# A change to a kernel

A Trainium2 kernel in raw Bass for eight cores. Each change is traced through the code before it is run; then its result is given, and at the end why.

## The inputs

The reference program's inputs, by name, type and shape, before any split over the cores:

~~~text
x: float32 [16, 512, 384]
adj: float32 [16, 512, 512]
L0_gnn_Wq: float32 [384, 384]
L0_gnn_Wk: float32 [384, 384]
L0_gnn_Wv: float32 [384, 384]
L0_gnn_bv: float32 [384]
L0_gnn_Wo: float32 [384, 384]
L0_gnn_bo: float32 [384]
L1_gnn_Wq: float32 [384, 384]
L1_gnn_bq: float32 [384]
L1_gnn_Wk: float32 [384, 384]
L1_gnn_bk: float32 [384]
L1_gnn_Wv: float32 [384, 384]
L1_gnn_bv: float32 [384]
L1_gnn_beta: float32 []
~~~

## The kernel

This version passes the check below. Parts that the changes do not touch are left out, as marked.

~~~python
from contextlib import ExitStack
from concourse import mybir
F32 = mybir.dt.float32
F32R = mybir.dt.float32r
ALU = mybir.AluOpType
ACT = mybir.ActivationFunctionType
P = 128
CORES = 8
ALL_GRAPHS = 16
B = ALL_GRAPHS // CORES
N, D, H = 512, 384, 12
HD = D // H
GH = P // HD
G = H // GH
C = N // P
HALF = N // 2
BLOCKS = 2 * G
WAVES = G * C
# ... lines 19 to 21 left out
WORK = 4
# ... lines 23 to 25 left out
DMA = 16
# ... lines 27 to 29 left out
PARTS = {"x": 1, "q": 1, "k": 2, "v": 2, "n": 1, "w": 1, "r": 1}
FREED_AFTER = {"t": 1, "x": 2, "q": 2, "k": 3, "v": 3, "n": 2, "r": 2, "w": 2}
FIRST_STEPS = [("q", 0), ("k", 0), 0, 1, 2, 3]
# ... lines 33 to 63 stand in the diff
    def __init__(self, layer, graph):
        self.layer, self.graph = layer, graph
    def before(self):
        return Unit(self.layer, self.graph - 1) if self.graph or not self.layer else Unit(0, B - 1)
LAST = Unit(1, B - 1)
class Signal:
    def __init__(self, sem, layer0=1, layer1=None):
        self.sem = sem
        self.per = (layer0, layer0 if layer1 is None else layer1)
    def at(self, unit, count):
        return unit.graph * self.per[unit.layer] + unit.layer * B * self.per[0] + count
    def begun(self, unit, count):
        return self.at(unit, count) > 0
def is_last(unit):
    return unit.layer == LAST.layer and unit.graph == LAST.graph
def place(t):
    wave = t // GH
# ... lines 81 to 87 stand in the diff
    return t - swaps_until(unit, t)
def two_layer_graph_attention(nc, x, x_turned, adj, wq0, wk0, wv0, bv0, wo0, bo0,
                              wq1, bq1, wk1, bk1, wv1, bv1, beta, out):
    with ExitStack() as ctx:
        def sb(name, shape, dt=F32):
            return ctx.enter_context(nc.sbuf_tensor(name, [P] + shape, dt))
        def signal(name, layer0=1, layer1=None):
            return Signal(ctx.enter_context(nc.semaphore(name)), layer0, layer1)
# ... lines 96 to 109 left out
        bias = sb("bias", [C, N])
        x_rows = sb("x_rows", [B, C, D])
        scratch = sb("scratch", [C, D])
        v_new = scratch
        out_rows = scratch
        spread = scratch[:].rearrange("p c d -> p (c d)").rearrange("p (g q) -> p g q", g=G)
        xT_hi = sb("xT_hi", [G, N], F32R)
        xT_lo = sb("xT_lo", [G, N], F32R)
# ... lines 118 to 132 stand in the diff
        var_eps = sb("var_eps", [C])
        rstd = sb("rstd", [C])
        ps_s = ctx.enter_context(nc.psum_tensor("ps_s", [P, GH, N], F32))
        ps_work = ctx.enter_context(nc.psum_tensor("ps_work", [P, WORK, N], F32))
# ... lines 137 to 142 left out
        w_pool_hi, w_pool_out = signal("w_pool_hi"), signal("w_pool_out")
# ... lines 144 to 147 left out
        xin_loaded = [signal(f"xin_loaded{i}") for i in range(B)]
        raw_loaded = signal("raw_loaded", 2 * DMA)
        scored = signal("scored", SLOTS_OF_UNIT)
        maxed = signal("maxed", SLOTS_OF_UNIT)
        expd = signal("expd", SLOTS_OF_UNIT)
# ... lines 153 to 159 stand in the diff
        spread_out = signal("spread_out", G, 0)
        bias_masked = signal("bias_masked", 0, C)
        bias_out = signal("bias_out", C)
        v_placed = signal("v_placed", G)
        att_hi_out, att_lo_out = signal("att_hi_out", G, 0), signal("att_lo_out", G, 0)
# ... lines 165 to 174 left out
        job_ready = {kind: signal(f"{kind}_ready", *counts) for kind, counts in per_job.items()}
        job_hi = {kind: signal(f"{kind}_hi_out", *per_job[kind]) for kind in "x"}
        job_out = {kind: signal(f"{kind}_out", *per_job[kind]) for kind in "qkvnr"}
        job_out |= {"w": summed, "x": signal("x_out", G, G)}
        def nodes(t, unit):
            return t[unit.graph].rearrange("(c p) d -> p c d", p=P)
        def features(t):
# ... lines 182 to 188 stand in the diff
        q_raw = wide(x_rows[:, 1].rearrange("p c d -> p (c d)")[:, 0:G * D])
        k_raw = wide(oT[:].rearrange("p g n -> p (g n)")[:, 0:G * D])
        one, rest, every = slice(0, P), slice(P, D), slice(0, D)
        q_scale = (float(D) ** -0.5, float(HD) ** -0.5)
# ... lines 193 to 196 left out
        def parts_of(i):
            _, m, columns, landed, factor = pieces[i]
# ... lines 199 to 205 left out
        def jobs_in(slot, own, post, nxt):
            whose_unit = {"own": own, "post": post, "next": nxt}
            return [(kind, whose_unit[whose], i, slot - start)
                    for kind, whose, i, start in SCHEDULES[own.layer, own.graph] if start <= slot < start + PARTS[kind]]
        def jobs_done(slot, own, post, nxt):
            return [(kind, unit, i) for kind, unit, i, part in jobs_in(slot, own, post, nxt)
                    if part == PARTS[kind] - 1]
# ... lines 213 to 223 stand in the diff
            taken, until, holder = {}, [0] * WORK, [None] * WORK
            def take(kind, unit, i, freed):
                seat = min(range(WORK), key=lambda n: until[n])
                taken[key(kind, unit, i)] = seat, holder[seat]
                until[seat], holder[seat] = freed, (kind, unit, i)
            for n, step in enumerate(first_steps()):
                if not isinstance(step, int):
                    take(*step, n - 100)
            slots_before = [0]
            def unit(own, post, nxt):
                for slot in range(SLOTS_OF_UNIT):
# ... lines 235 to 249 stand in the diff
        def coming(slot, own, nxt):
            unit, t = (own, slot + GH) if slot + GH < SLOTS_OF_UNIT else (nxt, slot + GH - SLOTS_OF_UNIT)
            return None if unit is None else (unit, t)
        seat_of = seats()
        def seat(kind, unit, i):
            return ps_work[:, seat_of[key(kind, unit, i)][0]]
        def seat_left(kind, unit, i):
            before = seat_of[key(kind, unit, i)][1]
            if before is None:
                return None
# ... lines 260 to 267 stand in the diff
            def load_weight(i):
                source, _, columns, landed, _ = pieces[i]
                sp.dma_start(landed[:, :, columns], features(source)[:, :, columns]).then_inc(w_loaded[i].sem, DMA)
            def load_raw_weight(i):
                if i > SECOND_PIECES:
                    sp.wait_ge(w_pool_out.sem, i - FIRST_PIECES)
                load_weight(i)
            def load_adj(unit, half):
                if bias_out.begun(unit, 2 * half):
                    sp.wait_ge(bias_out.sem, bias_out.at(unit, 2 * half))
                sp.dma_start(adj_raw, nodes(adj, unit)[:, 2 * half:2 * half + 2, :]).then_inc(raw_loaded.sem, DMA)
            def load_xin(graph):
                sp.dma_start(x_rows[:, graph], nodes(x, Unit(0, graph))).then_inc(xin_loaded[graph].sem, DMA)
            def store(unit):
# ... lines 282 to 299 stand in the diff
                if starting:
# ... lines 301 to 307 stand in the diff
                if switching:
                    sp.wait_ge(bias_out.sem, bias_out.at(own, C))
# ... lines 310 to 334 stand in the diff
            for t in range(G):
                sp.dma_start(xT_raw[:, t], x_turned[0, P * t:P * t + P]).then_inc(xT_loaded[t].sem, DMA)
            load_adj(first, 0)
            for i in (2, 3, 4):
                load_weight(i)
            sp.dma_start(bv_row[:, 0, :], bv0.partition_broadcast(P)).then_inc(setup_loaded.sem, DMA)
            sp.dma_start(bv_row[:, 1, :], bv1.partition_broadcast(P)).then_inc(setup_loaded.sem, DMA)
            sp.dma_start(bo_row[:], bo0.partition_broadcast(P)).then_inc(setup_loaded.sem, DMA)
            sp.dma_start(beta_col[:], beta.partition_broadcast(P)).then_inc(setup_loaded.sem, DMA)
            sp.dma_start(bq_col[:], bq1.rearrange("(g p) -> p g", p=P),
                         allow_slow_non_contiguous=True).then_inc(setup_loaded.sem, DMA)
            sp.dma_start(bk_col[:], bk1.rearrange("(g p) -> p g", p=P),
                         allow_slow_non_contiguous=True).then_inc(setup_loaded.sem, DMA)
# ... lines 348 to 351 left out
            sp.wait_ge(stored.sem, B * C * DMA)
        @block.gpsimd
        def _(pool):
# ... lines 355 to 381 left out
            def make_bias(unit, c):
                raw_rows, to = adj_raw[:, c % 2, :], bias[:, c, :]
                before, covered = unit.before(), GH * (WAVES - C + c + 1)
# ... lines 385 to 388 left out
                if unit.layer == 0:
                    pool.tensor_tensor(to, raw_rows, raw_rows, ALU.add).then_inc(bias_out.sem, 1)
                else:
                    pool.tensor_scalar(to, raw_rows, 0.0, MASKED, ALU.is_le, ALU.mult).then_inc(bias_masked.sem, 1)
            def att_lo_part(unit, g):
                pool.wait_ge(att_hi_out.sem, att_hi_out.at(unit, g + 1))
                pool.tensor_tensor(attT_lo[:, g, :], oT[:, g, :], attT_hi[:, g, :].bitcast(F32),
                                   ALU.subtract).then_inc(att_lo_out.sem, 1)
            def add_output_bias(unit):
                rows = x_rows[:, unit.graph]
                pool.wait_ge(xin_loaded[unit.graph].sem, DMA)
                pool.tensor_tensor(rows, rows, bo_row[:, None, :].to_broadcast([P, C, D]), ALU.add)\
                    .then_inc(bo_added.sem, 1)
            def add_residual(unit, chunks):
                rows = x_rows[:, unit.graph]
                for c in chunks:
                    pool.wait_ge(job_out["n"].sem, job_out["n"].at(unit, c + 1))
                    pool.tensor_tensor(rows[:, c, :], out_rows[:, c, :], rows[:, c, :], ALU.add)\
                        .then_inc(summed.sem, 1)
            def invert_deviation(unit, done, chunks):
                pool.wait_ge(var_out.sem, var_out.at(unit, done))
                pool.tensor_tensor(rstd[:, chunks], var_eps[:, chunks], pow_col[:, chunks], ALU.pow)\
                    .then_inc(rstd_out.sem, 1)
            def spread_inverse(unit, g):
# ... lines 413 to 427 stand in the diff
                switching = nxt is not None and nxt.layer != own.layer
                if post is None:
                    for c in range(2, C):
# ... lines 431 to 438 left out
                elif post.layer == 0:
                    pool.wait_ge(v_placed.sem, v_placed.at(own, G))
# ... lines 441 to 466 left out
            pool.affine_select(out=ident[:], in_=ident[:], compare_op=ALU.not_equal, fill=1.0, base=0,
                               pattern=[[-1, P]], channel_multiplier=1).then_inc(setup_pool.sem, 1)
            for c in range(2):
                make_bias(Unit(0, 0), c)
            split_weight(3)
            split_weight(4)
# ... lines 473 to 479 stand in the diff
        def _(pe):
            def products(ps, a, b, part, of):
                terms = [(s, m, t) for s, m in ((a[0], b[0]), (a[0], b[1]), (a[1], b[0])) for t in range(G)]
                size = -(-len(terms) // of)
                for k, (s, m, t) in enumerate(terms):
                    if k // size == part:
                        mm = pe.matmul(ps, s(t), m(t), start=(k == 0), stop=(k == len(terms) - 1))
                return mm
            def cols(tile, *at):
                lead, (a, b) = at[:-1], at[-1]
                return lambda t: tile[(slice(None), *lead, t, slice(a, b))]
            def first_query_product(ps_job):
# ... lines 492 to 498 left out
                for t in range(G):
                    pe.wait_ge(job_out["x"].sem, t + 1)
                    mm = pe.matmul(ps_job, w_hi[:, 0, t, 0:P], xT_lo[:, t, :], start=False, stop=(t == G - 1))
                return mm
            def job(kind, unit, i, part, ps_job):
                of = PARTS[kind]
                w, xT = (w_hi, w_lo), (xT_hi, xT_lo)
                if kind == "x":
                    if i == 0:
                        pe.wait_ge(normed.sem, normed.at(Unit(0, unit.graph), C))
                    for c in range(C):
                        mm = pe.transpose(ps_job[:, P * c:P * c + P], x_rows[:, unit.graph, c, P * i:P * i + P],
                                          ident[:])
                elif kind in "qk":
                    m = "qk".index(kind)
                    if kind == "q" and i == unit.layer == unit.graph == 0:
                        mm = first_query_product(ps_job)
                    else:
                        pe.wait_ge(job_out["x"].sem, job_out["x"].at(unit, G))
                        if unit.layer or i:
                            pe.wait_ge(w_pool_out.sem, 5 + m if unit.layer else 1 + m)
                        else:
                            pe.wait_ge(first_lo_out.sem, 1 + m)
                        mm = products(ps_job, [cols(t, m, (P * i, P * i + P)) for t in w],
                                      [cols(t, (0, N)) for t in xT], part, of)
                elif kind == "v":
                    if i == 0 and part == 0:
                        pe.wait_ge(job_out["x"].sem, job_out["x"].at(unit, G))
                        weights_split, count = (w_pool_out, 4) if unit.layer else (first_lo_out, 3)
                        pe.wait_ge(weights_split.sem, count)
                    mm = products(ps_job[:, 0:D], [cols(t, (P * i, P * i + P)) for t in xT],
# ... lines 530 to 536 stand in the diff
                    pe.wait_ge(spread_out.sem, spread_out.at(unit, i + 1))
                    for c in range(C):
                        mm = pe.transpose(ps_job[:, P * c:P * c + P], spread[:, i, P * c:P * c + P], ident[:])
                elif kind == "w":
                    if i == 0:
                        pe.wait_ge(w_pool_out.sem, 3)
                        pe.wait_ge(att_lo_out.sem, att_lo_out.at(unit, G))
                    mm = products(ps_job[:, 0:D], [cols(t, (P * i, P * i + P)) for t in (attT_hi, attT_lo)],
                                  [cols(t, (0, D)) for t in (wo_hi, wo_lo)], part, of)
                if part == of - 1:
                    mm.then_inc(job_ready[kind].sem, 1)
            def wait_for_seat(kind, unit, i):
                left = seat_left(kind, unit, i)
                if left is not None:
                    pe.wait_ge(*left)
# ... lines 552 to 555 left out
            def score(unit, wave):
                g, c = wave // C, wave % C
                if c == 0:
                    pe.wait_ge(job_out["q"].sem, job_out["q"].at(unit, g + 1))
                    pe.wait_ge(job_out["k"].sem, job_out["k"].at(unit, g + 1))
                for t in range(GH * wave, GH * wave + GH):
# ... lines 562 to 565 left out
                    pe.matmul(ps_s[:, t % GH, :], q_sb[rows, g, P * c:P * c + P], k_sb[rows, g, :], start=True,
                              stop=True, tile_position=(HD * h, 0)).then_inc(scored.sem, 1)
            def turn(unit, t):
                wait_for_seat("t", unit, t)
                pe.wait_ge(expd.sem, expd.at(unit, t + 1))
                to = seat("t", unit, t)
                for kc in range(C):
# ... lines 573 to 596 stand in the diff
                    if scoring is not None and slot % GH == 0:
# ... lines 598 to 607 stand in the diff
            for step in first_steps():
                if step == 0:
                    score(Unit(0, 0), 0)
                elif not isinstance(step, int):
# ... lines 612 to 619 stand in the diff
        def _(act):
            def split_weight(i):
                hi, _, landed, factor = parts_of(i)
                act.wait_ge(w_loaded[i].sem, DMA)
                act.activation(hi, landed, ACT.Copy, scale=factor).then_inc(first_hi_out.sem, 1)
            def job(kind, unit, i):
# ... lines 626 to 628 left out
                act.wait_ge(job_ready[kind].sem, job_ready[kind].at(unit, i + 1))
                if kind == "v":
                    if i == 0 and v_placed.begun(unit, 0):
                        act.wait_ge(v_placed.sem, v_placed.at(unit, 0))
# ... lines 633 to 635 left out
                        elif post.graph >= 0:
                            act.wait_ge(job_ready["r"].sem, job_ready["r"].at(post, G))
                    act.activation(v_new[:, i, :], ps_job[:, 0:D], ACT.Copy).then_inc(job_out["v"].sem, 1)
                    return
                if kind == "x":
                    act.activation(xT_hi[:, i, :], ps_job, ACT.Copy).then_inc(job_hi[kind].sem, 1)
                    return
                before, to, col = unit.before(), *{"q": (q_sb, bq_col), "k": (k_sb, bk_col)}[kind]
                if scored.begun(before, GH * C * (i + 1)):
                    act.wait_ge(scored.sem, scored.at(before, GH * C * (i + 1)))
                if unit.layer:
                    done = act.activation(to[:, i, :], ps_job, ACT.Identity, bias=col[:, i:i + 1])
                else:
                    done = act.activation(to[:, i, :], ps_job, ACT.Copy)
                done.then_inc(job_out[kind].sem, 1)
            def att_hi_part(unit, own, g):
                act.wait_ge(job_ready["k"].sem, job_ready["k"].at(own, G))
                act.wait_ge(job_out["r"].sem, job_out["r"].at(unit, g + 1))
                act.activation(attT_hi[:, g, :], oT[:, g, :], ACT.Copy).then_inc(att_hi_out.sem, 1)
            def exponentials(unit, t):
                b, _, _, c, h = place(t)
                if t % (2 * GH) == 0:
                    if inverted.begun(unit, b - RING + 1):
                        act.wait_ge(inverted.sem, inverted.at(unit, b - RING + 1))
                act.wait_ge(maxed.sem, maxed.at(unit, t + 1))
                act.activation(probs[:, t // GH % HELD, t % GH, :], minus_s[:, t // GH % HELD, t % GH, :], ACT.Exp,
# ... lines 662 to 683 stand in the diff
                        for todo in jobs_done(slot - 1, own, post, nxt):
# ... lines 685 to 695 stand in the diff
                    if scoring is not None:
                        exponentials(*scoring)
            split_weight(0)
            split_weight(1)
            for t in range(G):
                act.wait_ge(xT_loaded[t].sem, DMA)
                act.activation(xT_hi[:, t, :], xT_raw[:, t, :], ACT.Copy).then_inc(xT_first_hi.sem, 1)
# ... lines 703 to 707 left out
                    job(*step)
            act.wait_ge(first_lo_out.sem, 3)
# ... lines 710 to 716 stand in the diff
                dve.sem_inc(waits_carried.sem, 1)
            def split_weight(i):
# ... lines 719 to 726 left out
            def maxima(unit, t):
                b, g, half, c, h = place(t)
                if t % GH == 0 and g == 0:
                    dve.wait_ge(bias_out.sem, bias_out.at(unit, 2 * half + c + 1))
# ... lines 731 to 735 left out
            def invert(unit, b):
                g, half = b // 2, b % 2
                at = (slice(None), slice(2 * half, 2 * half + 2), slice(GH * g, GH * g + GH))
                dve.wait_ge(expd.sem, expd.at(unit, 2 * GH * (b + 1)))
                before = unit.before()
                if b == 0 and not before.layer and before.graph >= 0:
# ... lines 742 to 750 stand in the diff
                                         ALU.mult).then_inc(inverting.sem, 1)
                dve.wait_ge(inverting.sem, inverting.at(unit, 3 * b + 3))
# ... lines 753 to 763 stand in the diff
                dve.wait_ge(summed.sem, summed.at(unit, c + 1))
                dve.bn_stats(stats[:, c, :], x_rows[:, unit.graph, c, :]).then_inc(stats_out.sem, 1)
            def job(kind, unit, i):
                if kind in "vqk":
                    return
                ps_job = seat(kind, unit, i)
                if kind == "x":
                    dve.wait_ge(job_hi[kind].sem, job_hi[kind].at(unit, i + 1))
                    dve.tensor_tensor(xT_lo[:, i, :], ps_job, xT_hi[:, i, :].bitcast(F32),
                                      ALU.subtract).then_inc(job_out[kind].sem, 1)
                    return
                dve.wait_ge(job_ready[kind].sem, job_ready[kind].at(unit, i + 1))
                if kind == "n":
                    if i % 2 == 0:
                        dve.wait_ge(inverted.sem, inverted.at(unit, BLOCKS - 1 + i // 2))
                    if i == 0:
# ... lines 780 to 792 stand in the diff
                        dve.wait_ge(bo_added.sem, bo_added.at(unit, 1))
                    rows = x_rows[:, unit.graph, i, :]
                    dve.tensor_tensor(rows, ps_job[:, 0:D], rows, ALU.add).then_inc(summed.sem, 1)
                    row_stats(unit, i)
            def layer_norm_mean(unit, first, end):
                dve.wait_ge(stats_out.sem, stats_out.at(unit, end))
                carry_wait()
                for c in range(first, end):
                    dve.bn_aggr(mean_var[:, c, :], stats[:, c, :]).then_inc(mean_out.sem, 1)
                dve.wait_ge(mean_out.sem, mean_out.at(unit, end))
                dve.tensor_scalar(var_eps[:, first:end], mean_var[:, first:end, 1], LN_EPS, None, ALU.add)\
                    .then_inc(var_out.sem, 1)
            def layer_norm(unit, c, done=1):
                dve.wait_ge(rstd_out.sem, rstd_out.at(unit, done))
# ... lines 807 to 809 left out
            def add_last_residual(c):
                dve.wait_ge(job_out["n"].sem, job_out["n"].at(LAST, c + 1))
# ... lines 812 to 841 left out
            for t in range(G):
                dve.wait_ge(xT_first_hi.sem, t + 1)
                dve.tensor_tensor(xT_lo[:, t, :], xT_raw[:, t, :], xT_hi[:, t, :].bitcast(F32),
                                  ALU.subtract).then_inc(job_out["x"].sem, 1)
# ... lines 846 to 849 left out
                else:
                    job(*step)
# ... lines 852 to 865 stand in the diff
_INS = ["x", "x_turned", "adj", "L0_gnn_Wq", "L0_gnn_Wk", "L0_gnn_Wv", "L0_gnn_bv", "L0_gnn_Wo", "L0_gnn_bo",
        "L1_gnn_Wq", "L1_gnn_bq", "L1_gnn_Wk", "L1_gnn_bk", "L1_gnn_Wv", "L1_gnn_bv", "L1_gnn_beta"]
# ... lines 868 to 881 left out
        for core in range(CORES):
# ... lines 883 to 889 left out
~~~

## The check

Each version is built for the chip and then run in the instruction-level simulator with its race detector on. The run must end, and the outputs must be finite and agree with the reference within bounds. A version can fail by a data race, a semaphore race, a deadlock, NaN or inf, wrong values, a read of memory that it has not written, or a refusal by the build. The simulator fills memory that was never written with NaN and refuses most reads of bytes that still belong to an earlier tile.

## Change 1, to the kernel above

~~~diff
--- before.py
+++ after.py
@@ -33,31 +33,31 @@
 SCHEDULES = {
     (0, 0): [
         ("v", "own", 0, 0), ("v", "own", 1, 2), ("q", "own", 1, 4), ("v", "own", 2, 5), ("k", "own", 1, 7),
-        ("v", "own", 3, 8), ("q", "own", 2, 12), ("k", "own", 2, 15), ("q", "next", 0, 27), ("k", "next", 0, 30),
-        ("v", "next", 0, 31), ("v", "next", 1, 34), ("k", "next", 1, 40), ("q", "next", 1, 42),
-        ("v", "next", 2, 45), ("v", "next", 3, 45)],
+        ("v", "own", 3, 8), ("q", "own", 2, 13), ("k", "own", 2, 17), ("q", "next", 0, 25), ("k", "next", 0, 28),
+        ("v", "next", 0, 32), ("v", "next", 1, 35), ("v", "next", 2, 38), ("q", "next", 1, 40),
+        ("v", "next", 3, 42), ("k", "next", 1, 45)],
     (0, 1): [
-        ("r", "post", 0, 7), ("q", "own", 2, 8), ("r", "post", 1, 9), ("k", "own", 2, 10),
-        ("r", "post", 2, 11), ("w", "post", 0, 16), ("w", "post", 1, 16), ("w", "post", 2, 17),
-        ("w", "post", 3, 18), ("x", "next", 0, 27), ("x", "next", 1, 28), ("x", "next", 2, 29),
-        ("q", "next", 0, 32), ("k", "next", 0, 33), ("v", "next", 0, 35), ("v", "next", 1, 37),
-        ("v", "next", 2, 41), ("v", "next", 3, 41), ("q", "next", 1, 43), ("k", "next", 1, 45)],
+        ("q", "own", 2, 5), ("r", "post", 0, 9), ("r", "post", 1, 10), ("k", "own", 2, 11), ("r", "post", 2, 13),
+        ("w", "post", 0, 18), ("w", "post", 1, 20), ("w", "post", 2, 21),
+        ("w", "post", 3, 22), ("x", "next", 0, 31), ("x", "next", 1, 32), ("x", "next", 2, 33),
+        ("q", "next", 0, 34), ("k", "next", 0, 36), ("v", "next", 0, 38), ("v", "next", 1, 40),
+        ("v", "next", 2, 41), ("v", "next", 3, 43), ("q", "next", 1, 44), ("k", "next", 1, 45)],
     (1, 0): [
-        ("r", "post", 0, 7), ("r", "post", 1, 8), ("q", "own", 2, 9), ("k", "own", 2, 9), ("r", "post", 2, 12),
-        ("w", "post", 0, 16), ("w", "post", 1, 17), ("w", "post", 2, 18), ("w", "post", 3, 19),
-        ("x", "next", 0, 27), ("x", "next", 1, 28), ("x", "next", 2, 29), ("q", "next", 0, 32),
-        ("k", "next", 0, 32), ("v", "next", 0, 35), ("v", "next", 1, 36), ("v", "next", 2, 39),
-        ("q", "next", 1, 39), ("v", "next", 3, 42), ("k", "next", 1, 45)],
+        ("q", "own", 2, 5), ("r", "post", 0, 9), ("r", "post", 1, 10), ("k", "own", 2, 11), ("r", "post", 2, 13),
+        ("w", "post", 0, 18), ("w", "post", 1, 20), ("w", "post", 2, 21), ("w", "post", 3, 22),
+        ("x", "next", 0, 31), ("x", "next", 1, 32), ("x", "next", 2, 33), ("q", "next", 0, 34),
+        ("k", "next", 0, 36), ("v", "next", 0, 38), ("v", "next", 1, 40), ("v", "next", 2, 41),
+        ("v", "next", 3, 43), ("q", "next", 1, 44), ("k", "next", 1, 45)],
     (1, 1): [
-        ("n", "post", 0, 7), ("n", "post", 1, 8), ("n", "post", 2, 9), ("n", "post", 3, 11),
-        ("q", "own", 2, 14), ("k", "own", 2, 16), ("n", "own", 0, 46), ("n", "own", 1, 46)],
+        ("q", "own", 2, 5), ("k", "own", 2, 9), ("n", "post", 0, 14), ("n", "post", 1, 16), ("n", "post", 2, 18),
+        ("n", "post", 3, 20)],
 }
-SPLIT_ATTENDED = (12, 13, 14)
+SPLIT_ATTENDED = (14, 15, 16)
 BIAS_SLOTS = (36, 40, 44, 47)
-NORM_SLOT = (21, 14)
-NORMED_SLOT = (23, 24)
-WEIGH_AT = (5, 5, 5, 5)
-O_COPY_AT = 7
+NORM_SLOT = (25, 23)
+NORMED_SLOT = (27, 32)
+WEIGH_AT = (8, 10)
+O_COPY_AT = 12
 HEADS = ((2, 3, 0, 1), (0, 1, 2, 3))
 SWAPPED = 2
 class Unit:
@@ -81,7 +81,15 @@
     block, c = wave // 2, wave % 2
     return block, block // 2, block % 2, c, HEADS[c][t % GH]
 def swapped_on_dve(unit, t):
-    return t % GH < SWAPPED and not (is_last(unit) and t // (2 * GH) == BLOCKS - 1)
+    return t % GH < SWAPPED and moves(unit, t // (GH * C))
+def moves(unit, g):
+    return not (is_last(unit) and g == G - 1)
+def nth_group(unit, g):
+    return G * (B * unit.layer + unit.graph) + g
+def chunk_of(h, half, swapped):
+    return 2 * half + ((h < SWAPPED) if swapped else (h >= SWAPPED))
+def row_of(h, half):
+    return GH * half + (h + SWAPPED) % GH
 def swaps_until(unit, t):
     return sum(swapped_on_dve(unit, n) for n in range(t))
 def turns_until(unit, t):
@@ -118,15 +126,18 @@
         attT_hi, attT_lo = xT_hi, xT_lo
         q_sb = sb("q_sb", [G, N])
         k_sb = sb("k_sb", [G, N])
-        v_sb = sb("v_sb", [G, C, P])
+        v_sb = sb("v_sb", [G + 1, C, P])
         minus_s = sb("minus_s", [HELD, GH, N])
         probs = minus_s
-        probsT = sb("probsT", [2, C, 2, GH, C, HD])
-        swapped = sb("swapped", [2, C, 2 * SWAPPED, C, HD])
+        turned_probs = sb("turned_probs", [2, C, GH, 2, P])
+        moved_probs = sb("moved_probs", [C, 2 * GH, C, HD])
+        swapped = sb("swapped", [2, C, 2 * GH, C, HD])
+        late_probs = swapped[:, nth_group(LAST, G - 1) % 2].rearrange("p k r c q -> p (k r c q)")\
+            .rearrange("p (c h e q) -> p c h e q", c=C, h=GH, e=2)
         minus_max = sb("minus_max", [RING, 2, GH])
         sums = sb("sums", [RING, 2, GH])
         live_row = sb("live_row", [C, H])
-        rinv = sb("rinv", [C, H])
+        rinv = sb("rinv", [B, C, H])
         oT = sb("oT", [G, N])
         stats = sb("stats", [C, 6])
         mean_var = sb("mean_var", [C, 2])
@@ -153,7 +164,7 @@
         turned = signal("turned", SLOTS_OF_UNIT // 2)
         turned_out = signal("turned_out", SLOTS_OF_UNIT // 2)
         swap_out = signal("swap_out", SLOTS_OF_UNIT // 2)
-        moved = [signal(f"moved{i}", G * C * C * DMA) for i in range(2)]
+        moved = [signal(f"moved{i}") for i in range(2)]
         o_ready, o_out = signal("o_ready", BLOCKS), signal("o_out", BLOCKS)
         inverting = signal("inverting", 3 * BLOCKS, 0)
         inverted = signal("inverted", BLOCKS)
@@ -182,7 +193,7 @@
             return t.rearrange("(t p) n -> p t n", p=P)
         def wide(tile):
             return tile.rearrange("p (t n) -> p t n", t=G)
-        first_raw = probsT[:].rearrange("p b a e h c q -> p (b a e h c q)")
+        first_raw = turned_probs[:].rearrange("p b c h e q -> p (b c h e q)")
         xT_raw = wide(first_raw[:, 0:G * N])
         v_raw = wide(first_raw[:, G * N:G * N + G * D])
         xT_next_raw = wide(scratch[:].rearrange("p c d -> p (c d)"))
@@ -213,11 +224,11 @@
         def first_steps():
             return [step if step in range(GH) else (step[0], Unit(0, 0), step[1]) for step in FIRST_STEPS]
         def last_jobs():
-            return [("n", LAST, i) for i in range(C // 2, C)]
-        def weighed_at(slot, own, post):
-            if slot > 2 * GH:
-                return own, slot // (2 * GH) - 1
-            return None if post is None else (post, BLOCKS - 1)
+            return [("n", LAST, i) for i in range(C)]
+        def weighed_at(slot, own, post, at):
+            if slot >= GH * C:
+                return (own, slot // (GH * C) - 1) if slot % (GH * C) == at else None
+            return (post, G - 1) if post is not None and slot == at else None
         def key(kind, unit, i):
             return kind, unit.layer, unit.graph, i
         def seats():
@@ -235,15 +246,16 @@
                     now = slots_before[0] + slot
                     if not swapped_on_dve(own, slot):
                         take("t", own, slot, now + FREED_AFTER["t"])
-                    weighed = weighed_at(slot, own, post)
-                    if slot % (2 * GH) == WEIGH_AT[0] and weighed is not None:
+                    weighed = weighed_at(slot, own, post, WEIGH_AT[0])
+                    if weighed is not None:
                         take("o", *weighed, now - WEIGH_AT[0] + O_COPY_AT + 0.9)
                     for kind, its_unit, i, part in jobs_in(slot, own, post, nxt):
                         if part == 0:
                             take(kind, its_unit, i, now + FREED_AFTER[kind])
                 slots_before[0] += SLOTS_OF_UNIT
             units(unit)
-            take("o", LAST, BLOCKS - 1, slots_before[0] + 1)
+            for half in range(2):
+                take("o", LAST, G - 1 + half, slots_before[0] + 1 + half)
             for n, (kind, its_unit, i) in enumerate(last_jobs()):
                 take(kind, its_unit, i, slots_before[0] + 2 + n)
             return taken
@@ -260,8 +272,9 @@
             kind, unit, i = before
             if kind == "t":
                 return turned_out.sem, turned_out.at(unit, turns_until(unit, i + 1))
-            done = o_out if kind == "o" else job_out[kind]
-            return done.sem, done.at(unit, i + 1)
+            if kind == "o":
+                return o_out.sem, o_out.at(unit, min(2 * (i + 1), BLOCKS))
+            return job_out[kind].sem, job_out[kind].at(unit, i + 1)
         block = ctx.enter_context(nc.Block())
         @block.sync
         def _(sp):
@@ -282,18 +295,18 @@
                 for c in range(C):
                     sp.wait_ge(normed.sem, normed.at(unit, c + 1))
                     sp.dma_start(out[unit.graph, P * c:P * c + P], x_rows[:, unit.graph, c]).then_inc(stored.sem, DMA)
-            def move_block(unit, b):
-                if is_last(unit) and b == BLOCKS - 1:
+            def move_group(unit, g):
+                if not moves(unit, g):
                     return
-                sp.wait_ge(swap_out.sem, swap_out.at(unit, swaps_until(unit, 2 * GH * (b + 1))))
-                if o_ready.begun(unit, b - 1):
-                    sp.wait_ge(o_ready.sem, o_ready.at(unit, b - 1))
-                to = probsT[:, b % 2].rearrange("p a e h c q -> p a (e h c q)")
+                parity = nth_group(unit, g) % 2
+                sp.wait_ge(swap_out.sem, swap_out.at(unit, 2 * GH * (g + 1)))
+                if o_ready.begun(unit, 2 * g):
+                    sp.wait_ge(o_ready.sem, o_ready.at(unit, 2 * g))
                 for a in range(C):
                     for kq in range(C):
-                        sp.dma_start(to[HD * kq:HD * kq + HD, a, SWAPPED * P:3 * SWAPPED * P],
-                                     swapped[HD * a:HD * a + HD, b % 2, kq].rearrange("p h c q -> p (h c q)"))\
-                            .then_inc(moved[b % 2].sem, DMA)
+                        sp.dma_start(moved_probs[HD * kq:HD * kq + HD, a].rearrange("p r c q -> p (r c q)"),
+                                     swapped[HD * a:HD * a + HD, parity, kq].rearrange("p r c q -> p (r c q)"))\
+                            .then_inc(moved[parity].sem, DMA)
             def unit(own, post, nxt):
                 starting = post is None
                 switching = nxt is not None and nxt.layer != own.layer
@@ -301,7 +314,6 @@
                     sp.wait_ge(w_pool_out.sem, 1)
                     sp.wait_ge(first_lo_out.sem, 1)
                     load_weight(5)
-                move_block(own, 0)
                 if starting:
                     sp.wait_ge(v_placed.sem, v_placed.at(own, G))
                     sp.dma_start(xT_next_raw, features(x_turned[1])).then_inc(xT_next_loaded.sem, DMA)
@@ -310,25 +322,23 @@
                     load_raw_weight(6)
                 elif nxt is not None:
                     load_adj(nxt, 0)
-                move_block(own, 1)
+                if not starting:
+                    move_group(post, G - 1)
+                move_group(own, 0)
                 if starting:
                     sp.wait_ge(w_pool_out.sem, 3)
                     load_xin(1)
                 if switching:
                     load_raw_weight(7)
-                move_block(own, 2)
-                if switching:
                     load_raw_weight(8)
-                move_block(own, 3)
+                move_group(own, 1)
                 if post is not None and post.layer:
                     store(post)
-                if switching:
-                    sp.wait_ge(w_pool_out.sem, 6)
-                    load_adj(nxt, 0)
-                move_block(own, 4)
                 if nxt is not None:
+                    if switching:
+                        sp.wait_ge(w_pool_out.sem, 6)
+                        load_adj(nxt, 0)
                     load_adj(nxt, 1)
-                move_block(own, 5)
             first = Unit(0, 0)
             load_weight(0)
             load_weight(1)
@@ -413,15 +423,15 @@
                 pool.wait_ge(inverted.sem, inverted.at(unit, 2 * g + 2))
                 at = (slice(None), slice(None), slice(GH * g, GH * g + GH), None)
                 pool.tensor_tensor(spread[:, g].rearrange("p (c h d) -> p c h d", c=C, h=GH),
-                                   rinv[at].to_broadcast([P, C, GH, HD]), live_row[at].to_broadcast([P, C, GH, HD]),
+                                   rinv[:, unit.graph][at].to_broadcast([P, C, GH, HD]), live_row[at].to_broadcast([P, C, GH, HD]),
                                    ALU.mult).then_inc(spread_out.sem, 1)
             def place_values(unit, g):
                 pool.wait_ge(job_out["v"].sem, job_out["v"].at(unit, C))
-                before = unit.before()
-                if o_ready.begun(before, 2 * g + 2):
-                    pool.wait_ge(o_ready.sem, o_ready.at(before, 2 * g + 2))
+                n = nth_group(unit, g)
+                if n > G:
+                    pool.wait_ge(o_ready.sem, 2 * (n - G))
                 cols = slice(P * g, P * g + P)
-                pool.tensor_tensor(v_sb[:, g], v_new[:, :, cols],
+                pool.tensor_tensor(v_sb[:, n % (G + 1)], v_new[:, :, cols],
                                    bv_row[:, unit.layer, None, cols].to_broadcast([P, C, P]),
                                    ALU.add).then_inc(v_placed.sem, 1)
             def unit(own, post, nxt):
@@ -473,7 +483,6 @@
             pool.wait_ge(setup_loaded.sem, 6 * DMA)
             pool.tensor_scalar(bq_col[:], bq_col[:], q_scale[1], None, ALU.mult).then_inc(setup_scaled.sem, 1)
             units(unit)
-            add_residual(LAST, range(C // 2))
             invert_deviation(LAST, 1, slice(0, C // 2))
             invert_deviation(LAST, 2, slice(C // 2, C))
         @block.tensor
@@ -530,7 +539,7 @@
                                   [cols(t, 2, (0, D)) for t in w], part, of)
                 elif kind == "n":
                     if i % 2 == 0:
-                        pe.wait_ge(o_out.sem, o_out.at(unit, BLOCKS - 1 + i // 2))
+                        pe.wait_ge(o_out.sem, o_out.at(unit, BLOCKS - 1 + i // 2 if is_last(unit) else BLOCKS))
                     for g in range(G):
                         mm = pe.transpose(ps_job[:, P * g:P * g + P], oT[:, g, P * i:P * i + P], ident[:])
                 elif kind == "r":
@@ -573,24 +582,40 @@
                     mm = pe.transpose(to[:, P * kc:P * kc + P], probs[:, t // GH % HELD, t % GH, P * kc:P * kc + P],
                                       ident[:])
                 mm.then_inc(turned.sem, 1)
-            def weigh_values(unit, b, kc):
-                g, half = b // 2, b % 2
-                if half == 0 and kc == 0:
+            def value(g, kc, h):
+                return v_sb[:, g % (G + 1), kc, HD * h:HD * h + HD]
+            def sum_at(unit, g, h):
+                return seat("o", unit, g)[HD * h:HD * h + HD].rearrange("p (e c q) -> p e c q", e=2, c=2)
+            def weigh_turned(unit, g):
+                pe.wait_ge(v_placed.sem, v_placed.at(unit, g + 1))
+                pe.wait_ge(turned_out.sem, turned_out.at(unit, turns_until(unit, GH * C * (g + 1))))
+                wait_for_seat("o", unit, g)
+                for kc in range(C):
+                    for h in range(GH):
+                        mm = pe.matmul(sum_at(unit, g, h)[:, :, chunk_of(h, 0, False)], value(nth_group(unit, g), kc, h),
+                                       turned_probs[:, nth_group(unit, g) % 2, kc, h], start=(kc == 0),
+                                       stop=(kc == C - 1))
+                mm.then_inc(o_ready.sem, 1)
+            def weigh_moved(unit, g):
+                n = nth_group(unit, g)
+                pe.wait_ge(moved[n % 2].sem, C * C * DMA * (n // 2 + 1))
+                for kc in range(C):
+                    for h in range(GH):
+                        of = moved_probs[:].rearrange("p a (e r) c q -> p e r c a q", e=2)
+                        mm = pe.matmul(sum_at(unit, g, h)[:, :, chunk_of(h, 0, True)], value(nth_group(unit, g), kc, h),
+                                       of[:, :, row_of(h, 0), kc], start=(kc == 0), stop=(kc == C - 1))
+                mm.then_inc(o_ready.sem, 1)
+            def weigh_late(unit, g, half):
+                if half == 0:
                     pe.wait_ge(v_placed.sem, v_placed.at(unit, g + 1))
-                if kc == 0:
-                    end = 2 * GH * (b + 1)
-                    pe.wait_ge(turned_out.sem, turned_out.at(unit, turns_until(unit, end)))
-                    if not (is_last(unit) and b == BLOCKS - 1):
-                        pe.wait_ge(moved[b % 2].sem, moved[b % 2].at(unit, C * C * DMA * (b // 2 + 1)))
-                    wait_for_seat("o", unit, b)
-                to = seat("o", unit, b)
-                for h in range(GH):
-                    mm = pe.matmul(to[HD * h:HD * h + HD, HALF * half:HALF * half + HALF],
-                                   v_sb[:, g, kc, HD * h:HD * h + HD],
-                                   probsT[:, b % 2, :, :, h, kc, :].rearrange("p a e q -> p e a q"),
-                                   start=(kc == 0), stop=(kc == C - 1))
-                if kc == C - 1:
-                    mm.then_inc(o_ready.sem, 1)
+                wait_for_seat("o", unit, g + half)
+                pe.wait_ge(turned_out.sem, turned_out.at(unit, turns_until(unit, GH * C * g + 2 * GH * (half + 1))))
+                for of, swapped_set in ((turned_probs[:, nth_group(unit, g) % 2], False), (late_probs, True)):
+                    for kc in range(C):
+                        for h in range(GH):
+                            mm = pe.matmul(sum_at(unit, g + half, h)[:, half, chunk_of(h, 0, swapped_set)], value(nth_group(unit, g), kc, h),
+                                           of[:, kc, h, half], start=(kc == 0), stop=(kc == C - 1))
+                mm.then_inc(o_ready.sem, 1)
             def unit(own, post, nxt):
                 for slot in range(SLOTS_OF_UNIT):
                     scoring = coming(slot, own, nxt)
@@ -598,10 +623,10 @@
                         score(scoring[0], scoring[1] // GH)
                     if not swapped_on_dve(own, slot):
                         turn(own, slot)
-                    weighed = weighed_at(slot, own, post)
-                    if weighed is not None:
-                        for kc in [kc for kc, at in enumerate(WEIGH_AT) if at == slot % (2 * GH)]:
-                            weigh_values(*weighed, kc)
+                    for weigh, at in zip((weigh_turned, weigh_moved), WEIGH_AT):
+                        weighed = weighed_at(slot, own, post, at)
+                        if weighed is not None:
+                            weigh(*weighed)
                     for todo in jobs_in(slot, own, post, nxt):
                         side_job(*todo)
             pe.wait_ge(setup_pool.sem, 6)
@@ -612,8 +637,8 @@
                     for part in range(PARTS[step[0]]):
                         side_job(*step, part)
             units(unit)
-            for kc in range(C):
-                weigh_values(LAST, BLOCKS - 1, kc)
+            for half in range(2):
+                weigh_late(LAST, G - 1, half)
             for todo in last_jobs():
                 side_job(*todo, 0)
         @block.scalar
@@ -662,22 +687,27 @@
                                bias=minus_max[:, b % RING, c, h:h + 1], scale=-1.0,
                                accum_out=sums[:, b % RING, c, h:h + 1]).then_inc(expd.sem, 1)
             def turned_copy(unit, t):
-                b, _, _, c, h = place(t)
-                if o_ready.begun(unit, b - 1):
-                    act.wait_ge(o_ready.sem, o_ready.at(unit, b - 1))
+                b, g, half, c, h = place(t)
+                late = t % GH < SWAPPED
+                if late:
+                    n = nth_group(unit, g)
+                    act.wait_ge(moved[n % 2].sem, C * C * DMA * (n // 2))
+                elif o_ready.begun(unit, 2 * g - 3):
+                    act.wait_ge(o_ready.sem, o_ready.at(unit, 2 * g - 3))
                 act.wait_ge(turned.sem, turned.at(unit, turns_until(unit, t + 1)))
-                act.activation(probsT[:, b % 2, :, c, h], seat("t", unit, t).rearrange("p (c a q) -> p a c q", c=C, a=C),
+                to = late_probs if late else turned_probs[:, nth_group(unit, g) % 2]
+                act.activation(to[:, :, h, half], seat("t", unit, t).rearrange("p (c q) -> p c q", c=C),
                                ACT.Copy).then_inc(turned_out.sem, 1)
-            def o_copy(unit, b):
-                g, half = b // 2, b % 2
+            def o_copy(unit, g, halves=slice(0, 2), bank=None):
                 before = unit.before()
-                act.wait_ge(o_ready.sem, o_ready.at(unit, b + 1))
+                act.wait_ge(o_ready.sem, o_ready.at(unit, 2 * g + halves.stop))
                 if before.layer and g == 0:
-                    act.wait_ge(job_ready["n"].sem, job_ready["n"].at(before, 2 * half + 2))
-                elif not before.layer and half == 0 and att_lo_out.begun(before, g + 1):
+                    act.wait_ge(job_ready["n"].sem, job_ready["n"].at(before, C))
+                elif not before.layer and att_lo_out.begun(before, g + 1):
                     act.wait_ge(att_lo_out.sem, att_lo_out.at(before, g + 1))
-                cols = slice(HALF * half, HALF * half + HALF)
-                act.activation(oT[:, g, cols], seat("o", unit, b)[:, cols], ACT.Copy).then_inc(o_out.sem, 1)
+                cols = slice(HALF * halves.start, HALF * halves.stop)
+                act.activation(oT[:, g, cols], seat("o", unit, g if bank is None else bank)[:, cols], ACT.Copy)\
+                    .then_inc(o_out.sem, halves.stop - halves.start)
             def unit(own, post, nxt):
                 for slot in range(SLOTS_OF_UNIT):
                     if slot:
@@ -685,11 +715,9 @@
                             job(*todo)
                     if post is not None and post.layer == 0 and slot in SPLIT_ATTENDED:
                         att_hi_part(post, own, SPLIT_ATTENDED.index(slot))
-                    if slot % (2 * GH) == O_COPY_AT:
-                        if slot > 2 * GH:
-                            o_copy(own, slot // (2 * GH) - 1)
-                        elif post is not None:
-                            o_copy(post, BLOCKS - 1)
+                    weighed = weighed_at(slot, own, post, O_COPY_AT)
+                    if weighed is not None:
+                        o_copy(*weighed)
                     if not swapped_on_dve(own, slot):
                         turned_copy(own, slot)
                     scoring = coming(slot, own, nxt)
@@ -710,7 +738,8 @@
             act.wait_ge(w_pool_out.sem, 2)
             act.wait_ge(setup_scaled.sem, 1)
             units(unit)
-            o_copy(LAST, BLOCKS - 1)
+            for half in range(2):
+                o_copy(LAST, G - 1, slice(half, half + 1), G - 1 + half)
         @block.vector
         def _(dve):
             def carry_wait():
@@ -742,9 +771,9 @@
                     dve.wait_ge(spread_out.sem, spread_out.at(before, G))
                 s, m = sums[:, b % RING], minus_max[:, b % RING]
                 if unit.layer:
-                    dve.reciprocal(rinv[at], s).then_inc(inverted.sem, 1)
+                    dve.reciprocal(rinv[:, unit.graph][at], s).then_inc(inverted.sem, 1)
                     return
-                dve.reciprocal(rinv[at], s).then_inc(inverting.sem, 1)
+                dve.reciprocal(rinv[:, unit.graph][at], s).then_inc(inverting.sem, 1)
                 dve.tensor_scalar(live_row[at], s, float(N), None, ALU.is_equal).then_inc(inverting.sem, 1)
                 dve.wait_ge(inverting.sem, inverting.at(unit, 3 * b + 2))
                 dve.scalar_tensor_tensor(live_row[at], m, 0.0, live_row[at], ALU.is_equal,
@@ -753,11 +782,12 @@
                 dve.tensor_scalar(live_row[at], live_row[at], -1.0, 1.0, ALU.mult, ALU.add)\
                     .then_inc(inverted.sem, 1)
             def swap(unit, t):
-                b, _, _, c, _ = place(t)
-                if t % (2 * GH) == 0 and moved[b % 2].begun(unit, C * C * DMA * (b // 2)):
-                    dve.wait_ge(moved[b % 2].sem, moved[b % 2].at(unit, C * C * DMA * (b // 2)))
+                _, g, half, c, h = place(t)
+                n = nth_group(unit, g)
+                if t % (C * GH) == 0 and n >= 2:
+                    dve.wait_ge(moved[n % 2].sem, C * C * DMA * (n // 2))
                 dve.wait_ge(expd.sem, expd.at(unit, t + 1))
-                dve.transpose(swapped[:, b % 2, :, SWAPPED * c + t % GH].rearrange("p k c q -> p c k q"),
+                dve.transpose(swapped[:, n % 2, :, row_of(h, half)].rearrange("p k c q -> p c k q"),
                               probs[:, t // GH % HELD, t % GH, :].rearrange("p (c k q) -> p c k q", c=C, k=C))\
                     .then_inc(swap_out.sem, 1)
             def row_stats(unit, c):
@@ -780,13 +810,12 @@
                         dve.wait_ge(v_placed.sem, v_placed.at(unit, G if is_last(unit) else 2 * G))
                     dve.tensor_tensor(out_rows[:, i, :].rearrange("p (h d) -> p h d", h=H),
                                       ps_job[:, 0:D].rearrange("p (h d) -> p h d", h=H),
-                                      rinv[:, i, :, None].to_broadcast([P, H, HD]),
+                                      rinv[:, unit.graph, i, :, None].to_broadcast([P, H, HD]),
                                       ALU.mult).then_inc(job_out["n"].sem, 1)
                     if i and not is_last(unit):
                         row_stats(unit, i - 1)
                 elif kind == "r":
-                    if i == G - 1:
-                        dve.wait_ge(o_out.sem, o_out.at(unit, BLOCKS))
+                    dve.wait_ge(o_out.sem, o_out.at(unit, 2 * (i + 1)))
                     dve.tensor_tensor(oT[:, i, :], ps_job, oT[:, i, :], ALU.mult).then_inc(job_out["r"].sem, 1)
                 elif kind == "w":
                     if i == 0:
@@ -852,14 +881,12 @@
             units(unit)
             invert(LAST, BLOCKS - 1)
             half = C // 2
-            for c in range(half):
-                row_stats(LAST, c)
-            layer_norm_mean(LAST, 0, half)
-            for c, todo in enumerate(last_jobs(), start=half):
+            for c, todo in enumerate(last_jobs()):
                 job(*todo)
                 add_last_residual(c)
-            for c in range(half, C):
                 row_stats(LAST, c)
+                if c == half - 1:
+                    layer_norm_mean(LAST, 0, half)
             layer_norm_mean(LAST, half, C)
             for c in range(C):
                 layer_norm(LAST, c, done=1 + c // half)
~~~

### Trace

1. The hunks, in order.
- SCHEDULES, SPLIT_ATTENDED, NORM slots, WEIGH_AT (8, 10), O_COPY_AT 12: job slots.
- `moves`, `nth_group`, `chunk_of`, `row_of`: group indices over 12 groups.
- Tiles: `v_sb` gets 4 groups, `probsT` becomes `turned_probs` and `moved_probs`, `swapped` doubles, `late_probs` aliases its parity 1, `rinv` gets B.
- `moved` changes its count; `first_raw` moves to `turned_probs`.
- `weighed_at`, `seats`, `seat_left`, last jobs: PSUM banks of `ps_work`.
- SP: `move_group` replaces `move_block`; weight and adjacency loads are reordered.
- Pool: `spread_inverse`, `place_values`; LAST residual removed.
- PE: `weigh_turned`, `weigh_moved`, `weigh_late`. ACT: `turned_copy`, `o_copy`. DVE: `invert`, `swap`, jobs n and r, tail.

2. Constants: HD = 32, GH = 4, G = 3, C = 4, BLOCKS = 6, 48 slots a unit. A group is 16 slots. Slots with t % 4 < 2 are swapped, so 8 per group, except in the last group of the last unit. `swap_out.at(unit, 2 * GH * (g + 1))` asks 8, 16, 24, matching 24 per unit.

3. Does the transposed layout carry the right values? `dve.transpose` leaves keys on partitions inside query quadrant a, at `swapped[.., kq, row, kc, q]`. The DMA copies source quadrant a to partitions 32·kq, slot a, 1024 contiguous floats. `weigh_moved` reads `p e r c a q` at row and kc, giving (e, a, q): 2 × 4 × 32 = 256 columns. The output is (e, chunk, 128), also 256. HEADS swaps heads 2,3 for c = 0 and 0,1 for c = 1; `chunk_of(h, 0, True)` gives 1 for h < 2 and 0 otherwise. `row_of` maps heads 2,3,0,1 to rows 0..3, plus 4 per half. All eight rows are filled once. The values line up.

4. Does the second group in a bank destroy the first? `weigh_turned` finishes kc = 0..3 in its 256 columns before `weigh_moved` sets start on the others. The Trainium skill's PSUM page says a first matmul clears bits over bank × quadrant and leaves data. The earlier chunk is complete, and each head has its own quadrant. It survives. `weigh_late` also finishes one chunk before the other, in two banks.

5. `turned_probs` reuse: `o_ready` gets turned +1, moved +1 per group. Group g waits `at(unit, 2g-3)`, the turned increment of g-2. For g = 0 of unit (0,1) that is 6-3 = 3: group 1's turned product. The right reader has finished.

6. `moved_probs` is single. Group n waits `o_ready` of 2n, after both products of n-1. n = 0 has no earlier reader; n = 10 waits 20. `weigh_moved` waits 256·(n//2+1): 256 for n = 0, 1280 for n = 9, 1536 for n = 10. Can another group's DMA fill that count? Group n+2 is issued only after n+1 is weighed, so the value comes from one set.

7. `swapped` reuse: `swap` waits 256·(n//2) when n >= 2. n = 2 waits 256, n = 9 waits 1024. The DMAs of n itself wait for the swaps, so they cannot meet this wait. For n = 11, `turned_copy` writes the alias `late_probs` in parity 1; it waits 1280, so group 9's DMAs have left. DVE does not swap there since `moves` is false. The alias is closed.

8. `v_sb`: group n uses slot n % 4; previous user n-4 ends at o_ready 2(n-3), exactly `2 * (n - G)`. n = 3 takes an unused slot; n = 4 waits 2; n = 11 waits 16, reached at slot 42 of (1,0). That precedes the DVE wait for `v_placed` at 2G in unit (1,1).

9. `rinv[:, unit.graph]`: job n of (1,0) reads graph 0 at slots 14..20 of (1,1), while `invert` writes graph 1. Layer-0 spreading of (0,1) is finished before `invert((1,0), 0)` passes its `spread_out` wait. `live_row` keeps the same wait. No overlap.

10. Could a bank wait form a cycle between the two products? The o bank is held from slot 8 to 12.9. In (1,0): slot 9 r0 takes a free seat, slot 10 the turn takes the third, `weigh_moved` follows, then r1. In (0,1) at 40..42: v0 until 41, o 44.9, v1 43, v2 44; the turn at 42 takes v0's seat. None takes o before slot 44's copy, and slot 46 takes it afterwards. No cycle appears. In the tail, `min(2 * (i + 1), BLOCKS)` gives 6 for both late banks; both copies need no n job.

11. `o_copy` now covers 512 columns and adds 2 to `o_out`; counts 2, 4, 6 agree with r (`2 * (i + 1)`) and n (6, or 5 then 6 for LAST). Overwriting `oT[:, g]` waits for attention's low part of the previous layer-0 unit, or all four n transposes of (1,0). Is an increment of 2 legal on ACT? The Trainium skill's overview gives compute increments as 1; whether the builder enforces this is not shown.

12. SP order: post's group 2 is moved before own group 0, and its swaps precede slot 8. In (0,1), weights 7 and 8 wait for Pool splits before `move_group(own, 1)`; their q and k readers are issued at slots 5 and 11. Pool's order in lines 441 to 466 is left out. The adjacency load follows group 1, whose waits end near slot 32, before bias slot 36.

13. Attention split: k own 2 ends at slot 12, r2 starts at 13, high parts at 14..16, w at 18. `x` starts at 31 after w ends at 23 and NORMED_SLOT 27. The LAST residual now follows each n on DVE; the later `row_stats` waits `summed`. Lines 812 onward are left out.

14. Space: `swapped` +16 KiB, `moved_probs` +16 KiB, `v_sb` +2 KiB, `rinv` +192 B, about 34.2 KiB. HELD and several tiles are left out, so the total cannot be formed. The visible large tiles leave this as real risk.

15. Weighing: no printed access is left open. The riskiest new one is ACT writing `late_probs` over `swapped`, closed by `act.wait_ge(moved[n % 2].sem, C * C * DMA * (n // 2))`. Remaining doubts are the space total and Pool's unseen order. The forecast is a pass.

Verdict before the run: it passes the check (chance of passing: 74 in 100).

### Result

The version passed the check.

## Why change 1 passed

A near version failed with a data race:

~~~text
PsumBankConflict: PSUM bank conflict (core 0): Activation READ(ps_work) and the earlier PE WRITE(ps_work) both use PSUM bank 4, partitions 0-31, and nothing orders them: the earlier instruction is PE instruction #1497 and engine Activation is only synchronized with PE instructions through #1484.
Prior Instruction I-2609 :  PE Matmult out=[dt.float32@ps_work_set+256:[[2048, 32], [1, 128]]] in=[dt.float32@turned_probs_set+7296:[[8192, 128], [1, 128]], dt.float32@v_sb_set+1920:[[2048, 128], [1, 32]]] start_tensor_calc=False stop_tensor_calc=True tile_size=(128, 32) tile_position=(0, 0) 
[cut]
~~~

From that version to this one:

~~~diff
--- before.py
+++ after.py
@@ -255,5 +255,6 @@
                 slots_before[0] += SLOTS_OF_UNIT
             units(unit)
-            take("o", LAST, G - 1, slots_before[0] + 1)
+            for half in range(2):
+                take("o", LAST, G - 1 + half, slots_before[0] + 1 + half)
             for n, (kind, its_unit, i) in enumerate(last_jobs()):
                 take(kind, its_unit, i, slots_before[0] + 2 + n)
@@ -273,5 +274,5 @@
                 return turned_out.sem, turned_out.at(unit, turns_until(unit, i + 1))
             if kind == "o":
-                return o_out.sem, o_out.at(unit, 2 * (i + 1))
+                return o_out.sem, o_out.at(unit, min(2 * (i + 1), BLOCKS))
             return job_out[kind].sem, job_out[kind].at(unit, i + 1)
         block = ctx.enter_context(nc.Block())
@@ -608,10 +609,10 @@
                 if half == 0:
                     pe.wait_ge(v_placed.sem, v_placed.at(unit, g + 1))
-                    wait_for_seat("o", unit, g)
+                wait_for_seat("o", unit, g + half)
                 pe.wait_ge(turned_out.sem, turned_out.at(unit, turns_until(unit, GH * C * g + 2 * GH * (half + 1))))
                 for of, swapped_set in ((turned_probs[:, nth_group(unit, g) % 2], False), (late_probs, True)):
                     for kc in range(C):
                         for h in range(GH):
-                            mm = pe.matmul(sum_at(unit, g, h)[:, half, chunk_of(h, 0, swapped_set)], value(nth_group(unit, g), kc, h),
+                            mm = pe.matmul(sum_at(unit, g + half, h)[:, half, chunk_of(h, 0, swapped_set)], value(nth_group(unit, g), kc, h),
                                            of[:, kc, h, half], start=(kc == 0), stop=(kc == C - 1))
                 mm.then_inc(o_ready.sem, 1)
@@ -698,5 +699,5 @@
                 act.activation(to[:, :, h, half], seat("t", unit, t).rearrange("p (c q) -> p c q", c=C),
                                ACT.Copy).then_inc(turned_out.sem, 1)
-            def o_copy(unit, g, halves=slice(0, 2)):
+            def o_copy(unit, g, halves=slice(0, 2), bank=None):
                 before = unit.before()
                 act.wait_ge(o_ready.sem, o_ready.at(unit, 2 * g + halves.stop))
@@ -706,5 +707,5 @@
                     act.wait_ge(att_lo_out.sem, att_lo_out.at(before, g + 1))
                 cols = slice(HALF * halves.start, HALF * halves.stop)
-                act.activation(oT[:, g, cols], seat("o", unit, g)[:, cols], ACT.Copy)\
+                act.activation(oT[:, g, cols], seat("o", unit, g if bank is None else bank)[:, cols], ACT.Copy)\
                     .then_inc(o_out.sem, halves.stop - halves.start)
             def unit(own, post, nxt):
@@ -739,5 +740,5 @@
             units(unit)
             for half in range(2):
-                o_copy(LAST, G - 1, slice(half, half + 1))
+                o_copy(LAST, G - 1, slice(half, half + 1), G - 1 + half)
         @block.vector
         def _(dve):
~~~

The place most easily broken is the tail, where the last group is weighed in two halves with no moved set. `weigh_late` sends half 0 and half 1 back to back, and `o_copy` on Activation reads half 0 once `o_ready` stands at 5 of the unit. PE does not wait for that copy, so its half-1 matmuls run beside the read.

In the near version both halves sat in one seat, `take("o", LAST, G - 1, ...)`. The message shows it: an Activation read of `ps_work` and PE matmult #1497, in bank 4, partitions 0-31, with Activation synchronized only through #1484. The written columns start at +256, outside the first half's 0-255, yet the bank is the same. The Trainium skill's PSUM page states the rule: two engines may not use one bank and quadrant at once, disjoint columns included.

Here `for half in range(2): take("o", LAST, G - 1 + half, ...)` gives each half its own seat. `sum_at(unit, g + half, h)` writes there, `seat("o", unit, g if bank is None else bank)` reads there, and `wait_for_seat("o", unit, g + half)` covers each seat's earlier holder. `min(2 * (i + 1), BLOCKS)` caps the wait for the fourth key, i = 3, at 6 instead of 8, a count that `LAST` never reaches.

On a chip. No chip run of this version is shown, and a pass in the simulator leaves that open.

The trace in hindsight. The forecast was right. Step 4 decided it with "in two banks", though it used this for the value question and never asked about PE beside Activation's read; step 15 then named another access as riskiest.

Step 10's sentence on the tail holds: the keys i = 2 and 3 both give 6, which guards the later takers of those two seats. Both copies have g = 2 and `before` is (1,0), and only the `before.layer and g == 0` arm waits for n, so neither copy needs an n job; they wait for `o_ready` 5 and 6. Step 13 is inexact in "Lines 812 onward are left out": lines 812 to 841 are left out, but the DVE tail stands in the diff.

Step 12 rested on left-out Pool lines, step 14 on an unformed space total. The pass settles the space doubt and the builder's acceptance of an Activation increment of 2.

To carry over. When an output is split so that one engine evacuates the first part while TensorE writes the second, check that the parts lie in different PSUM banks or different quadrants, or that the second write waits for the first read; disjoint columns are not enough.
